# A change to a kernel

A Trainium2 kernel in raw Bass. Each change is traced through the code before it is run; then its result is given, and at the end why.

## The inputs

From the reference program:

~~~python
kernel_name = 'mk_rec_standalone_d1_rec_r8_1f0f46'
_drawn_inputs = setup_inputs
def setup_inputs(seed: int=0):
    np.random.seed(seed)
    _w = jnp.asarray
    def _rec_inputs():
        import jax
        import jax.numpy as jnp
        _rk = jax.random.key(seed)
        r_hist_items = -0.000161372 + 0.999968 * jax.random.normal(jax.random.fold_in(_rk, 1), (512, 200, 128), jnp.float32)
        r_hist_mask = jax.random.bernoulli(jax.random.fold_in(_rk, 2), 0.5013, (512, 200))
        r_hist_age_hours = jax.random.uniform(jax.random.fold_in(_rk, 3), (512, 200), jnp.float32, 0.0, 168)
        r_hist_popularity = jax.random.uniform(jax.random.fold_in(_rk, 4), (512, 200), jnp.float32, 0.0, 0.999999)
        return (r_hist_items, r_hist_mask, r_hist_age_hours, r_hist_popularity)
    r_hist_items, r_hist_mask, r_hist_age_hours, r_hist_popularity = _rec_inputs()
    def _L0_rec_setup():
        import jax, jax.numpy as jnp
        import numpy as np
        B, T, D = (512, 200, 128)
        K_SHORT = 5
        key = jax.random.key(seed)
        ks = jax.random.split(key, 8)
        hist_items = jax.random.normal(ks[0], (B, T, D), dtype=jnp.float32)
        hist_mask = jax.random.randint(ks[1], (B, T), 0, 2).astype(bool)
        hist_mask = hist_mask.at[:, 0].set(True)
        hist_age_hours = jax.random.uniform(ks[2], (B, T), dtype=jnp.float32) * 168.0
        hist_popularity = jax.random.uniform(ks[3], (B, T), dtype=jnp.float32)
        s = 1.0 / float(np.sqrt(D))
        Wq = jax.random.normal(ks[4], (D, D), dtype=jnp.float32) * s
        Wk = jax.random.normal(ks[5], (D, D), dtype=jnp.float32) * s
        Wv = jax.random.normal(ks[6], (D, D), dtype=jnp.float32) * s
        gate_w = jax.random.normal(ks[7], (1, 2), dtype=jnp.float32) * 0.5
        gate_b = jnp.zeros((1,), dtype=jnp.float32)
        ln_gamma = jnp.ones((D,), dtype=jnp.float32)
        ln_beta = jnp.zeros((D,), dtype=jnp.float32)
        decay_alpha = jnp.asarray(0.05, dtype=jnp.float32)
        return {'hist_items': hist_items, 'hist_mask': hist_mask, 'hist_age_hours': hist_age_hours, 'hist_popularity': hist_popularity, 'Wq': Wq, 'Wk': Wk, 'Wv': Wv, 'gate_w': gate_w, 'gate_b': gate_b, 'ln_gamma': ln_gamma, 'ln_beta': ln_beta, 'decay_alpha': decay_alpha}
    _L0_rec_all = _L0_rec_setup()
    _L0_rec_in = {k: v for k, v in _L0_rec_all.items() if k in ('Wq', 'Wk', 'Wv', 'gate_w', 'gate_b', 'ln_gamma', 'ln_beta', 'decay_alpha')}
    del _L0_rec_all
    return {'r_hist_items': r_hist_items, 'r_hist_mask': r_hist_mask, 'r_hist_age_hours': r_hist_age_hours, 'r_hist_popularity': r_hist_popularity, 'L0_rec_Wq': _L0_rec_in['Wq'], 'L0_rec_Wk': _L0_rec_in['Wk'], 'L0_rec_Wv': _L0_rec_in['Wv'], 'L0_rec_gate_w': _L0_rec_in['gate_w'], 'L0_rec_gate_b': _L0_rec_in['gate_b'], 'L0_rec_ln_gamma': _L0_rec_in['ln_gamma'], 'L0_rec_ln_beta': _L0_rec_in['ln_beta'], 'L0_rec_decay_alpha': _L0_rec_in['decay_alpha']}
def setup_inputs(seed=0):
    import zlib
    import numpy as np
    out = dict(_drawn_inputs(seed))
    spreads = {'L0_rec_ln_gamma': (1.0, 0.2), 'L0_rec_ln_beta': (0.0, 0.1)}
    factors = {'r_hist_popularity': 64.0, 'L0_rec_gate_w': 8.0}
    for name, (base, spread) in spreads.items():
        noise = np.random.default_rng([zlib.crc32(name.encode()), seed]).standard_normal(out[name].shape)
        drawn = base * np.exp(spread * noise) if base else spread * noise
        out[name] = jnp.asarray(drawn.astype(out[name].dtype))
    for name, factor in factors.items():
        out[name] = (out[name] * factor).astype(out[name].dtype)
    return out
~~~

## The kernel

This version passes the check below. Parts that the changes do not touch are left out, as marked.

~~~python
import concourse.bass as bass
from concourse import mybir
from concourse.alu_op_type import AluOpType as ALU
from contextlib import ExitStack
F32 = mybir.dt.float32
U8 = mybir.dt.uint8
I32 = mybir.dt.int32
U32 = mybir.dt.uint32
ACT = mybir.ActivationFunctionType
AX = mybir.AxisListType
NUSER, NITEM, D = 512, 200, 128
P = 128
LAST = 5
PU = 8
ROWS = NITEM // PU
TU = P // PU
NTILE = NUSER // TU
PAIR = 2
NPAIR = NTILE // PAIR
GP = 4
NGROUP = NPAIR // GP
SLOTS = GP * PAIR
PROWS = PAIR * ROWS
CG = 4
PUSERS = PAIR * TU
NPROD = (ROWS + 1) // 2
CUT = NPROD // 2
BIG = 3.0e38
SCALE = float(D) ** -0.5
DOTS = 14
VPROD = 4
GPROD = ROWS - DOTS - VPROD
GCHUNKS = ((0, GPROD // 2), (GPROD // 2, GPROD))
POOL_IDENT = 5
POOL_CONSTANTS = 17
def build(nc, items, mask, age, pop, Wq, Wk, Wv, gate_w, gate_b, gamma, beta, decay_alpha, out):
    items_t = items.rearrange("u t d -> (u t d)").rearrange("(g p n) -> g p n", p=P, n=ROWS * D)
    items_rows = items.rearrange("u t d -> (u t) d")
# ... lines 39 to 42 left out
    with ctx:
        def sb(name, shape, dt=F32):
            return ctx.enter_context(nc.sbuf_tensor(name, shape, dt))
        def bank(name):
            return ctx.enter_context(nc.psum_tensor(name, [P, 512], F32))
        def sem(name):
            return ctx.enter_context(nc.semaphore(name))
        x = sb("x", [P, SLOTS, ROWS * D])
        wq, wk, wv = sb("wq", [P, D]), sb("wk", [P, D]), sb("wv", [P, D])
        wqk, wv_t = sb("wqk", [P, D]), sb("wv_t", [P, D])
        ident = sb("ident", [P, P])
        ones = sb("ones", [P, 1])
        own = sb("own", [P, TU])
        fold = sb("fold", [P, 2, 3, TU])
        own_rows = sb("own_rows", [P, CG * 2, TU])
        spread = sb("spread", [P, 2, TU, PU])
        gam, bet = sb("gam", [P, D]), sb("bet", [P, D])
        gw, gb, da = sb("gw", [P, 2]), sb("gb", [P, 1]), sb("da", [P, 1])
        mask_p = sb("mask_p", [P, NTILE, ROWS], U8)
# ... lines 62 to 82 left out
        pblk = sb("pblk", [P, 2, PAIR, ROWS, TU])
        sums = sb("sums", [P, PAIR, 2 * D])
        cnt_rows = sb("cnt_rows", [P, NTILE])
        rcnt_rows = sb("rcnt_rows", [P, NTILE])
        mean_p = sb("mean_p", [P, PAIR * P])
        query = sb("query", [P, 2, PAIR, D])
        vprod = sb("vprod", [P, PAIR, VPROD * D])
        gprod = sb("gprod", [P, PAIR, GPROD * D])
        score = sb("score", [P, 2, PAIR, ROWS])
        kept = sb("kept", [P, PROWS])
        pmax = sb("pmax", [P, PAIR])
        umax = sb("umax", [PAIR, TU])
        nmax = sb("nmax", [PAIR, P])
        nmax_p = sb("nmax_p", [P, PAIR])
        ex = sb("ex", [P, PAIR, ROWS])
        wts = sb("wts", [P, PAIR, ROWS])
        wsum = sb("wsum", [P, GP * PAIR])
        wsum_blk = sb("wsum_blk", [P, GP * PAIR, TU])
        wx = sb("wx", [P, PAIR, 2 * D])
        rden = sb("rden", [P, 1])
        att, att_t = sb("att", [P, D]), sb("att_t", [P, D])
# ... lines 104 to 110 left out
        ps_chain = bank("ps_chain")
        ps_max = bank("ps_max")
        ps_wx = bank("ps_wx0"), bank("ps_wx1")
        ps_group = bank("ps_group")
        ps_fin = bank("ps_fin")
        c_mean = ps_chain[:, 256:512]
        c_query = ps_chain[:, 0:PAIR * D]
        x_loaded = [sem(f"x_loaded{i}") for i in range(SLOTS)]
        ld_weights, ld_mask_p = sem("ld_weights"), sem("ld_mask_p")
        ld_mask_u, ld_age_p, ld_users, ld_small = sem("ld_mask_u"), sem("ld_age_p"), sem("ld_users"), sem("ld_small")
# ... lines 121 to 129 left out
        sum_done, sum_copied = sem("sum_done"), sem("sum_copied")
        cnt_ready, cnt_spread, rcnt_rows_ready = sem("cnt_ready"), sem("cnt_spread"), sem("rcnt_rows_ready")
        mean_done, mean_copied = sem("mean_done"), sem("mean_copied")
        query_done, query_ready = sem("query_done"), sem("query_ready")
        vprod_ready, gprod_ready = sem("vprod_ready"), sem("gprod_ready")
        dots_done, vsums_done, gsums_done = sem("dots_done"), sem("vsums_done"), sem("gsums_done")
        kept_ready, pmax_ready, pmax_turned = sem("kept_ready"), sem("pmax_ready"), sem("pmax_turned")
        umax_ready, nmax_ready, nmax_turned = sem("umax_ready"), sem("nmax_ready"), sem("nmax_turned")
        nmax_copied = sem("nmax_copied")
        exp_done, wts_ready, pblk_ready = sem("exp_done"), sem("wts_ready"), sem("pblk_ready")
        wx_done, wx_copied, wx_folded = sem("wx_done"), sem("wx_copied"), sem("wx_folded")
        wsum_ready, den_done, rden_ready, att_ready = (
            sem("wsum_ready"), sem("den_done"), sem("rden_ready"), sem("att_ready"))
        att_turned, att_t_ready, long_done = sem("att_turned"), sem("att_t_ready"), sem("long_done")
# ... lines 144 to 146 left out
        pe_passed, pool_passed, dve_passed = sem("pe_passed"), sem("pool_passed"), sem("dve_passed")
        y_stored = sem("y_stored")
        block = ctx.enter_context(nc.Block())
        def steps(eng, step, last_step, first=0):
            for k in range(first, GP):
                step(0, k)
            with eng.Fori(1, NGROUP) as g:
                for k in range(GP):
                    step(g, k)
            for s in range(NPAIR, last_step + 1):
                step(s // GP, s % GP)
        def has(s, back, n=NPAIR):
            return not isinstance(s, int) or 0 <= s - back < n
# ... lines 160 to 171 left out
            def step(g, k):
                s = g * GP + k
                for t in range(PAIR):
                    if has(s, GP):
                        sp.wait_ge(wx_done, (s - GP) * PAIR + t + 1)
                    load(s, k, t)
# ... lines 178 to 194 left out
        def _(pool):
            made = [0]
            def link(ins):
                made[0] += 1
                ins.then_inc(pool_setup, 1)
                pool.wait_ge(pool_setup, made[0])
            def select(ap, op, pattern, base, mult, fill):
                link(nc.gpsimd.affine_select(out=ap, in_=ap, compare_op=op, fill=fill, base=base,
                                             pattern=pattern, channel_multiplier=mult))
            def build_mblk(s, k):
                for t in range(PAIR):
# ... lines 206 to 208 left out
                    nc.gpsimd.tensor_tensor(mblk[:, k % 2, t, :, :], own[:, :].unsqueeze(1).broadcast_to([P, ROWS, TU]),
                                            m.unsqueeze(2).broadcast_to([P, ROWS, TU]), ALU.mult).then_inc(mblk_ready, 1)
            def build_pblk(s, k):
                for t in range(PAIR):
                    pool.wait_ge(wts_ready, s * PAIR + t + 1)
                    if has(s, 2):
                        pool.wait_ge(wx_done, (s - 2) * PAIR + t + 1)
                    nc.gpsimd.tensor_tensor(pblk[:, k % 2, t, :, :], own[:, :].unsqueeze(1).broadcast_to([P, ROWS, TU]),
                                            wts[:, t, :].unsqueeze(2).broadcast_to([P, ROWS, TU]), ALU.mult
                                            ).then_inc(pblk_ready, 1)
            def products(s, k, t):
                pool.wait_ge(query_ready, s + 1)
                if has(s, 1):
                    pool.wait_ge(gsums_done, (s - 1) * PAIR + t + 1)
                r0 = DOTS + VPROD
                for a, b in GCHUNKS:
                    nc.gpsimd.tensor_tensor(gprod[:, t, a * D:b * D].rearrange("p (r d) -> p r d", d=D),
                                            rows((k % GP) * PAIR + t, r0 + a, r0 + b),
                                            query[:, k % 2, t, :].unsqueeze(1).broadcast_to([P, b - a, D]),
                                            ALU.mult).then_inc(gprod_ready, 1)
            def inverse_deviation(q):
                pool.wait_ge(var_ready, q + 1)
                nc.gpsimd.tensor_tensor(rstd[:, :], vare[:, :], half[:, :], ALU.pow).then_inc(rstd_ready, 1)
# ... lines 232 to 236 left out
            link(nc.gpsimd.tensor_copy(own_rows[:, :, :], own[:, :].unsqueeze(1).broadcast_to([P, CG * 2, TU])))
            pool.wait_ge(mask_ready, 1)
            build_mblk(0, 0)
            link(nc.gpsimd.memset(fold[:, :, :, :].rearrange("p a t u -> p (a t u)"), 0.0))
            for c in range(CG):
                select(fold[:, :, 1, :], ALU.not_equal, [[-TU, 2], [-1, TU]], -32 * c, 1, 1.0)
            for rr in range(2):
                link(nc.gpsimd.tensor_copy(spread[:, rr, :, :], fold[:, rr, 1, :].unsqueeze(2)
                                           .broadcast_to([P, TU, PU])))
            link(nc.gpsimd.iota(pos[:, :], [[1, NITEM]], base=0, channel_multiplier=0,
                                allow_small_or_imprecise_dtypes=True))
            link(nc.gpsimd.iota(user0[:, :], [[NITEM * P, NGROUP]], base=0, channel_multiplier=NITEM,
# ... lines 249 to 251 left out
            def gather(g):
                if has(g, 1):
                    pool.wait_ge(short_part, g * LAST)
                nc.gpsimd.tensor_copy(group_row[:, :], first_row[:, bass.ds(g, 1)]).then_inc(row_copied, 1)
                pool.wait_ge(row_copied, g + 1)
                pool.sem_inc(pool_passed, 1)
                nc.gpsimd.indirect_dma_start(
                    out=taken[:, :, :].rearrange("p i d -> p (i d)"), out_offset=None, in_=items_rows,
                    in_offset=bass.IndirectOffsetOnAxis(ap=group_row[:, :], axis=0)).then_inc(gathered, 16)
            def step(g, k):
                s = g * GP + k
                if has(s, 0) and has(s, 1):
                    build_mblk(s, k)
                if k == 1 and has(s, 0):
                    gather(g)
                if has(s, 1):
                    for t in range(PAIR):
                        products(s - 1, k - 1, t)
                if has(s, 2):
                    build_pblk(s - 2, k)
                if k == 3 and has(g, 1, NGROUP):
                    inverse_deviation(g - 1)
            pool.wait_ge(rows_ready, 1)
            steps(pool, step, NPAIR + 3)
            assert made[0] == POOL_CONSTANTS
        @block.tensor
        def _(pe):
            def sum_rows(dst, blk, i, k, t, ms=range(NPROD)):
                for m in ms:
                    n = min(2, ROWS - 2 * m)
                    c = 32 * (m % CG)
                    ins = nc.tensor.matmul(dst[c:c + n * TU, 0:n * D],
                                           blk[:, k % 2, t, 2 * m:2 * m + n, :].rearrange("p r u -> p (r u)"),
                                           x[:, i + t, 2 * m * D:(2 * m + n) * D],
                                           start=(m < CG), stop=(m >= NPROD - CG))
                return ins
            def mean_rows(src, t):
                for rr in range(2):
                    ins = nc.tensor.matmul(c_mean[:, t * P:(t + 1) * P], src[:, t, rr * D:(rr + 1) * D],
                                           spread[:, rr, :, :].rearrange("p u c -> p (u c)"),
                                           start=(rr == 0), stop=(rr == 1))
                return ins
            def fold_rows(dst, src):
                for t in range(PAIR):
                    for rr in range(2):
                        ins = nc.tensor.matmul(dst, fold[:, rr, 1 - t:3 - t, :].rearrange("p t u -> p (t u)"),
                                               src[:, t, rr * D:(rr + 1) * D], start=(t + rr == 0), stop=(t + rr == 2))
                return ins
            def masked_sums(s, g, k, t, ms=range(NPROD)):
                if ms[0] == 0:
                    pe.wait_ge(x_loaded[k * PAIR + t], g * 16 + 16)
                    pe.wait_ge(mblk_ready, s * PAIR + t + 1)
                    if has(s, 1):
                        pe.wait_ge(sum_copied, (s - 1) * PAIR + t + 1)
                ins = sum_rows(ps_sum[t], mblk, k * PAIR, k, t, ms)
                if ms[-1] == NPROD - 1:
                    ins.then_inc(sum_done, 1)
            def weighted_sums(s, k, t):
                pe.wait_ge(pblk_ready, s * PAIR + t + 1)
                if has(s, 1):
                    pe.wait_ge(wx_copied, (s - 1) * PAIR + t + 1)
                sum_rows(ps_wx[t], pblk, (k % GP) * PAIR, k, t).then_inc(wx_done, 1)
            def step(g, k):
                s = g * GP + k
                if has(s, 0):
                    masked_sums(s, g, k, 0)
                if has(s, 2):
                    pe.wait_ge(pmax_ready, s - 1)
                    if has(s, 3):
                        pe.wait_ge(exp_done, s - 2)
                    nc.tensor.transpose(ps_max[0:PAIR, 0:P], pmax[:, :], ident[:, :]).then_inc(pmax_turned, 1)
                if has(s, 0):
                    masked_sums(s, g, k, 1, range(CUT))
                if has(s, 2):
                    pe.wait_ge(nmax_ready, s - 1)
                    pe.sem_inc(pe_passed, 1)
                    nc.tensor.transpose(ps_max[:, P:P + PAIR], nmax[:, :], ident[0:PAIR, 0:PAIR]).then_inc(nmax_turned, 1)
                if has(s, 0):
                    masked_sums(s, g, k, 1, range(CUT, NPROD))
                if has(s, 3):
                    pe.wait_ge(wx_copied, (s - 2) * PAIR)
                    if k == 3 and has(g, 1):
                        pe.wait_ge(att_ready, g)
                    c = 32 * ((k - 3) % GP)
                    fold_rows(ps_group[c:c + PUSERS, 0:D], wx).then_inc(wx_folded, 1)
                if k == 2 and has(g, 1, NGROUP):
                    pe.wait_ge(wsum_ready, g)
                    nc.tensor.matmul(ps_fin[:, 0:1], wsum_blk[:, :, :].rearrange("p t u -> p (t u)"), ones[:, :],
                                     start=True, stop=True).then_inc(den_done, 1)
                if k == 3 and has(g, 1, NGROUP):
                    pe.wait_ge(att_t_ready, g)
                    nc.tensor.matmul(ps_fin[:, 256:384], att_t[:, :], wv_t[:, :], start=True, stop=True
                                     ).then_inc(long_done, 1)
                if has(s, 0):
                    if has(s, 1):
                        pe.wait_ge(query_ready, s)
                    for t in range(PAIR):
                        pe.wait_ge(sum_copied, s * PAIR + t + 1)
                        ins = mean_rows(sums, t)
                    ins.then_inc(mean_done, 1)
                if has(s, 2):
                    weighted_sums(s - 2, k - 2, 0)
                if has(s, 0):
                    pe.wait_ge(mean_copied, s + 1)
                    for t in range(PAIR):
                        ins = nc.tensor.matmul(c_query[:, t * D:(t + 1) * D], mean_p[:, t * P:(t + 1) * P], wqk[:, :],
                                               start=True, stop=True)
                    ins.then_inc(query_done, 1)
                if has(s, 2):
                    weighted_sums(s - 2, k - 2, 1)
                if k == 2 and has(g, 1, NGROUP):
                    pe.wait_ge(att_ready, g)
                    nc.tensor.transpose(ps_fin[:, 128:256], att[:, :], ident[:, :]).then_inc(att_turned, 1)
            pe.wait_ge(ld_weights, 48)
            pe.wait_ge(pool_setup, POOL_IDENT)
            nc.tensor.matmul(ps_fin[:, 0:D], wq[:, :], wk[:, :], start=True, stop=True)
            nc.tensor.transpose(ps_fin[:, 128:256], wv[:, :], ident[:, :]).then_inc(wqk_done, 1)
            pe.wait_ge(pool_setup, POOL_CONSTANTS)
            pe.wait_ge(wqk_ready, 2)
            pe.wait_ge(cnt_ready, 1)
# ... lines 372 to 375 left out
        def _(act):
            def sum_products(s, k, t, which, a, b):
# ... lines 378 to 382 left out
                if which == "g":
                    act.wait_ge(gprod_ready, (s * PAIR + t) * len(GCHUNKS) + (1 if b <= GCHUNKS[0][1] else 2))
                for r in range(a, b):
                    src = prod[:, t, r * D:(r + 1) * D]
                    ins = nc.scalar.activation(src, src, ACT.Copy, accum_out=score[:, k % 2, t, r0 + r:r0 + r + 1])
                if b == n:
                    ins.then_inc(vsums_done if which == "v" else gsums_done, 1)
            def copy_sums(s, t):
                act.wait_ge(sum_done, s * PAIR + t + 1)
                nc.scalar.activation(sums[:, t, :], ps_sum[t][:, 0:2 * D], ACT.Copy,
                                     scale=rcnt_rows[:, bass.ds(s * PAIR + t, 1)]).then_inc(sum_copied, 1)
            def step(g, k):
                s = g * GP + k
                if has(s, 1):
                    sum_products(s - 1, k - 1, 0, "v", 0, VPROD)
                if has(s, 3):
                    if has(s, 4):
                        act.wait_ge(wx_folded, s - 3)
                    for t in range(PAIR):
                        act.wait_ge(wx_done, (s - 3) * PAIR + t + 1)
                        nc.scalar.activation(wx[:, t, :], ps_wx[t][:, 0:2 * D], ACT.Copy).then_inc(wx_copied, 1)
                if has(s, 0):
                    if has(s, 1):
                        act.wait_ge(mean_done, s)
                    copy_sums(s, 0)
                if has(s, 2):
                    act.wait_ge(nmax_turned, s - 1)
                    nc.scalar.activation(nmax_p[:, :], ps_max[:, P:P + PAIR], ACT.Copy).then_inc(nmax_copied, 1)
                    act.wait_ge(nmax_copied, s - 1)
                    for t in range(PAIR):
                        ins = nc.scalar.activation(ex[:, t, :], kept[:, t * ROWS:(t + 1) * ROWS], ACT.Exp,
                                                   bias=nmax_p[:, t:t + 1])
                    ins.then_inc(exp_done, 1)
                if has(s, 0):
                    copy_sums(s, 1)
                if has(s, 1):
                    sum_products(s - 1, k - 1, 1, "v", 0, VPROD)
                if has(s, 0):
                    act.wait_ge(mean_done, s + 1)
                    nc.scalar.activation(mean_p[:, :], c_mean, ACT.Copy).then_inc(mean_copied, 1)
                if has(s, 1):
                    sum_products(s - 1, k - 1, 0, "g", 0, GCHUNKS[0][1])
                    sum_products(s - 1, k - 1, 0, "g", GCHUNKS[0][1], GPROD)
                if has(s, 0):
                    act.wait_ge(query_done, s + 1)
                    if has(s, 2):
                        act.wait_ge(dots_done, (s - 1) * PAIR)
                        act.wait_ge(gprod_ready, (s - 1) * PAIR * len(GCHUNKS))
                    nc.scalar.activation(query[:, k % 2, :, :].rearrange("p t d -> p (t d)"), c_query, ACT.Copy
                                         ).then_inc(query_ready, 1)
                if has(s, 1):
                    sum_products(s - 1, k - 1, 1, "g", 0, GCHUNKS[0][1])
                    sum_products(s - 1, k - 1, 1, "g", GCHUNKS[0][1], GPROD)
            act.wait_ge(sp_exp_in, 1)
            nc.scalar.activation(soft[:, 1:2], soft[:, 0:1], ACT.Exp).then_inc(sp_exp, 1)
            act.wait_ge(sp_ln_in, 1)
            nc.scalar.activation(soft[:, 3:4], soft[:, 2:3], ACT.Ln).then_inc(sp_ln, 1)
            act.wait_ge(rcnt_rows_ready, 1)
            step(0, 0)
            act.wait_ge(gate_in, 1)
            nc.scalar.activation(st[:, 12:14, :], st[:, 10:12, :], ACT.Exp).then_inc(gate_exp, 1)
            act.wait_ge(alpha_ready, 1)
            act.wait_ge(ld_age_p, 16)
            nc.scalar.activation(decay[:, :], age_p[:, :], ACT.Exp, scale=soft[:, 5:6]).then_inc(decay_exp, 1)
            steps(act, step, NPAIR + 2, first=1)
        @block.vector
        def _(dve):
            made = [0]
            def link(ins):
                made[0] += 1
                ins.then_inc(dve_setup, 1)
                dve.wait_ge(dve_setup, made[0])
            V = nc.vector
# ... lines 456 to 484 left out
            def setup_masked_decay():
                dve.wait_ge(mask_ready, 1)
                mp = mask_f[:, :, :].rearrange("p g r -> p (g r)")
                link(V.tensor_scalar(hide[:, :], mp, -1.0, BIG, ALU.add, ALU.mult))
                dve.wait_ge(decay_exp, 1)
                link(V.scalar_tensor_tensor(out=decay[:, :], in0=decay[:, :], scalar=1e-12, in1=mp,
                                            op0=ALU.add, op1=ALU.mult))
# ... lines 492 to 539 left out
            def user_max(s):
                dve.wait_ge(pmax_turned, s + 1)
                V.tensor_reduce(umax[:, :], ps_max[0:PAIR, 0:P].rearrange("t (u c) -> t u c", c=PU), AX.X, ALU.max
                                ).then_inc(umax_ready, 1)
                dve.wait_ge(umax_ready, s + 1)
                V.tensor_scalar(nmax[:, :].rearrange("t (u c) -> t u c", c=PU),
                                umax[:, :].unsqueeze(2).broadcast_to([PAIR, TU, PU]), -1.0, None, ALU.mult
                                ).then_inc(nmax_ready, 1)
            def weights(s, k):
                dve.wait_ge(exp_done, s + 1)
                if has(s, 1):
                    dve.wait_ge(pblk_ready, s * PAIR)
                for t in range(PAIR):
                    i = (k % GP) * PAIR + t
                    V.scalar_tensor_tensor(out=wts[:, t, :], in0=ex[:, t, :], scalar=1.0,
                                           in1=decay[:, bass.ds(s * PROWS + t * ROWS, ROWS)],
                                           op0=ALU.mult, op1=ALU.mult, accum_out=wsum[:, i:i + 1]).then_inc(wts_ready, 1)
            def products(s, k, t):
                dve.wait_ge(query_ready, s + 1)
                if has(s, 1):
                    dve.wait_ge(vsums_done, (s - 1) * PAIR + t + 1)
                V.tensor_tensor(vprod[:, t, :].rearrange("p (r d) -> p r d", d=D),
                                rows((k % GP) * PAIR + t, DOTS, DOTS + VPROD),
                                query[:, k % 2, t, :].unsqueeze(1).broadcast_to([P, VPROD, D]),
                                ALU.mult).then_inc(vprod_ready, 1)
            def dots(s, k, t, a, b):
                for r in range(a, b):
                    ins = V.scalar_tensor_tensor(out=junk_v[:, t, r, :], in0=x[:, (k % GP) * PAIR + t, r * D:(r + 1) * D],
                                                 scalar=1.0, in1=query[:, k % 2, t, :], op0=ALU.mult, op1=ALU.mult,
                                                 accum_out=score[:, k % 2, t, r:r + 1])
                if a < b == DOTS:
                    ins.then_inc(dots_done, 1)
            def finish_att(g):
                dve.wait_ge(den_done, g)
                V.reciprocal(rden[:, :], ps_fin[:, 0:1]).then_inc(rden_ready, 1)
                dve.wait_ge(rden_ready, g)
                dve.wait_ge(wx_folded, g * GP)
                V.tensor_scalar(att[:, :], ps_group[:, 0:D], rden[:, :], None, ALU.mult).then_inc(att_ready, 1)
# ... lines 578 to 596 left out
            def finish_scale(g):
                dve.wait_ge(norm_ready, g)
                V.tensor_tensor(y1[:, :], y0[:, :], gam[:, :], ALU.mult).then_inc(scaled_ready, 1)
            def finish_shift(g):
                dve.wait_ge(scaled_ready, g)
                V.tensor_tensor(y[:, bass.ds(g - 1, 1), :].rearrange("p q d -> p (q d)"), y1[:, :], bet[:, :], ALU.add
                                ).then_inc(y_ready, 1)
            def step(g, k):
                s = g * GP + k
                fin = has(g, 1, NGROUP)
                if has(s, 1):
                    products(s - 1, k - 1, 0)
                    products(s - 1, k - 1, 1)
                if has(s, 2):
                    mask_and_max(s - 2, k)
                if k == 3 and fin:
                    dve.wait_ge(att_turned, g)
                    V.tensor_copy(att_t[:, :], ps_fin[:, 128:256]).then_inc(att_t_ready, 1)
                if has(s, 1):
                    dots(s - 1, k - 1, 0, 0, 3)
                if has(s, 2):
                    user_max(s - 2)
                if has(s, 1):
                    dots(s - 1, k - 1, 0, 3, 10)
                if has(s, 2):
                    weights(s - 2, k - 2)
                if k == 1 and fin:
                    dve.wait_ge(wts_ready, (s - 1) * PAIR)
                    V.tensor_tensor(wsum_blk[:, :, :], own[:, :].unsqueeze(1).broadcast_to([P, GP * PAIR, TU]),
                                    wsum[:, :].unsqueeze(2).broadcast_to([P, GP * PAIR, TU]), ALU.mult
                                    ).then_inc(wsum_ready, 1)
                if k == 0 and fin:
                    for i in range(LAST):
                        short_term(g - 1, i)
                        if has(s, 1):
                            dots(s - 1, k - 1, 0, 10 + i, min(11 + i, DOTS))
                elif k == 2 and fin:
                    finish_att(g)
                    dots(s - 1, k - 1, 0, 10, DOTS) if has(s, 1) else None
                elif k == 3 and fin:
                    for i, part in enumerate((finish_user, finish_stats, finish_moments, finish_variance)):
                        part(g)
                        if has(s, 1):
                            dots(s - 1, k - 1, 0, 10 + i, min(11 + i, DOTS))
                elif has(s, 1):
                    dots(s - 1, k - 1, 0, 10, DOTS)
                if k == 3 and fin:
                    if has(s, 1):
                        dots(s - 1, k - 1, 1, 0, DOTS - 6)
                    for i, part in enumerate((finish_centre, finish_scale, finish_shift)):
                        part(g)
                        if has(s, 1):
                            dots(s - 1, k - 1, 1, DOTS - 6 + 2 * i, DOTS - 4 + 2 * i)
                elif has(s, 1):
                    dots(s - 1, k - 1, 1, 0, DOTS)
            setup_early()
            setup_decay()
            setup_gate()
            step(0, 0)
            step(0, 1)
            setup_masked_decay()
            setup_last_weights()
            steps(dve, step, NPAIR + 3, first=2)
    return nc
def kernel(**inputs):
# ... lines 662 to 668 left out
    for name in names:
        a = _np.ascontiguousarray(inputs[name])
        arrays[f"in_{name}_dram"] = a
        args.append(nc.dram_tensor(f"in_{name}_dram", a.shape, mybir.dt.from_np(a.dtype), kind="ExternalInput").ap())
    out = nc.dram_tensor("out_dram", (NUSER, D), F32, kind="ExternalOutput").ap()
# ... lines 674 to 677 left out
~~~

## The check

Each version is built for the chip and then run in the instruction-level simulator with its race detector on. The run must end, and the outputs must be finite and agree with the reference within bounds. A version can fail by a data race, a semaphore race, a deadlock, NaN or inf, wrong values, a read of memory that it has not written, or a refusal by the build. The simulator fills memory that was never written with NaN and refuses most reads of bytes that still belong to an earlier tile.

## Change 1, to the kernel above

~~~diff
--- before.py
+++ after.py
@@ -25,6 +25,7 @@
 PUSERS = PAIR * TU
 NPROD = (ROWS + 1) // 2
 CUT = NPROD // 2
+CUT_SUMS, CUT_MEAN = 5, 10
 BIG = 3.0e38
 SCALE = float(D) ** -0.5
 DOTS = 14
@@ -32,7 +33,7 @@
 GPROD = ROWS - DOTS - VPROD
 GCHUNKS = ((0, GPROD // 2), (GPROD // 2, GPROD))
 POOL_IDENT = 5
-POOL_CONSTANTS = 17
+POOL_CONSTANTS = 15
 def build(nc, items, mask, age, pop, Wq, Wk, Wv, gate_w, gate_b, gamma, beta, decay_alpha, out):
     items_t = items.rearrange("u t d -> (u t d)").rearrange("(g p n) -> g p n", p=P, n=ROWS * D)
     items_rows = items.rearrange("u t d -> (u t) d")
@@ -55,7 +56,6 @@
         own = sb("own", [P, TU])
         fold = sb("fold", [P, 2, 3, TU])
         own_rows = sb("own_rows", [P, CG * 2, TU])
-        spread = sb("spread", [P, 2, TU, PU])
         gam, bet = sb("gam", [P, D]), sb("bet", [P, D])
         gw, gb, da = sb("gw", [P, 2]), sb("gb", [P, 1]), sb("da", [P, 1])
         mask_p = sb("mask_p", [P, NTILE, ROWS], U8)
@@ -84,7 +84,7 @@
         sums = sb("sums", [P, PAIR, 2 * D])
         cnt_rows = sb("cnt_rows", [P, NTILE])
         rcnt_rows = sb("rcnt_rows", [P, NTILE])
-        mean_p = sb("mean_p", [P, PAIR * P])
+        mean = sb("mean", [P, PAIR, TU])
         query = sb("query", [P, 2, PAIR, D])
         vprod = sb("vprod", [P, PAIR, VPROD * D])
         gprod = sb("gprod", [P, PAIR, GPROD * D])
@@ -113,8 +113,8 @@
         ps_wx = bank("ps_wx0"), bank("ps_wx1")
         ps_group = bank("ps_group")
         ps_fin = bank("ps_fin")
-        c_mean = ps_chain[:, 256:512]
-        c_query = ps_chain[:, 0:PAIR * D]
+        c_mean = ps_chain[:, 256:256 + TU]
+        c_query = ps_chain[:, 0:D]
         x_loaded = [sem(f"x_loaded{i}") for i in range(SLOTS)]
         ld_weights, ld_mask_p = sem("ld_weights"), sem("ld_mask_p")
         ld_mask_u, ld_age_p, ld_users, ld_small = sem("ld_mask_u"), sem("ld_age_p"), sem("ld_users"), sem("ld_small")
@@ -217,7 +217,7 @@
                                             wts[:, t, :].unsqueeze(2).broadcast_to([P, ROWS, TU]), ALU.mult
                                             ).then_inc(pblk_ready, 1)
             def products(s, k, t):
-                pool.wait_ge(query_ready, s + 1)
+                pool.wait_ge(query_ready, s * PAIR + t + 1)
                 if has(s, 1):
                     pool.wait_ge(gsums_done, (s - 1) * PAIR + t + 1)
                 r0 = DOTS + VPROD
@@ -240,9 +240,6 @@
             link(nc.gpsimd.memset(fold[:, :, :, :].rearrange("p a t u -> p (a t u)"), 0.0))
             for c in range(CG):
                 select(fold[:, :, 1, :], ALU.not_equal, [[-TU, 2], [-1, TU]], -32 * c, 1, 1.0)
-            for rr in range(2):
-                link(nc.gpsimd.tensor_copy(spread[:, rr, :, :], fold[:, rr, 1, :].unsqueeze(2)
-                                           .broadcast_to([P, TU, PU])))
             link(nc.gpsimd.iota(pos[:, :], [[1, NITEM]], base=0, channel_multiplier=0,
                                 allow_small_or_imprecise_dtypes=True))
             link(nc.gpsimd.iota(user0[:, :], [[NITEM * P, NGROUP]], base=0, channel_multiplier=NITEM,
@@ -260,19 +257,20 @@
                     in_offset=bass.IndirectOffsetOnAxis(ap=group_row[:, :], axis=0)).then_inc(gathered, 16)
             def step(g, k):
                 s = g * GP + k
+                if has(s, 2):
+                    products(s - 2, k - 2, 1)
                 if has(s, 0) and has(s, 1):
                     build_mblk(s, k)
                 if k == 1 and has(s, 0):
                     gather(g)
                 if has(s, 1):
-                    for t in range(PAIR):
-                        products(s - 1, k - 1, t)
+                    products(s - 1, k - 1, 0)
                 if has(s, 2):
-                    build_pblk(s - 2, k)
-                if k == 3 and has(g, 1, NGROUP):
-                    inverse_deviation(g - 1)
+                    build_pblk(s - 2, k - 2)
+                if k == 0 and has(g, 2, NGROUP):
+                    inverse_deviation(g - 2)
             pool.wait_ge(rows_ready, 1)
-            steps(pool, step, NPAIR + 3)
+            steps(pool, step, NPAIR + 4)
             assert made[0] == POOL_CONSTANTS
         @block.tensor
         def _(pe):
@@ -285,12 +283,18 @@
                                            x[:, i + t, 2 * m * D:(2 * m + n) * D],
                                            start=(m < CG), stop=(m >= NPROD - CG))
                 return ins
-            def mean_rows(src, t):
+            def make_mean(s, t):
+                pe.wait_ge(sum_copied, s * PAIR + t + 1)
+                if t > 0 or has(s, 1):
+                    pe.wait_ge(query_ready, s * PAIR + t)
                 for rr in range(2):
-                    ins = nc.tensor.matmul(c_mean[:, t * P:(t + 1) * P], src[:, t, rr * D:(rr + 1) * D],
-                                           spread[:, rr, :, :].rearrange("p u c -> p (u c)"),
+                    ins = nc.tensor.matmul(c_mean, sums[:, t, rr * D:(rr + 1) * D], fold[:, rr, 1, :],
                                            start=(rr == 0), stop=(rr == 1))
-                return ins
+                ins.then_inc(mean_done, 1)
+            def make_query(s, t):
+                pe.wait_ge(mean_copied, s * PAIR + t + 1)
+                nc.tensor.matmul(c_query, mean[:, t, :].unsqueeze(2).broadcast_to([P, TU, PU]), wqk[:, :],
+                                 start=True, stop=True).then_inc(query_done, 1)
             def fold_rows(dst, src):
                 for t in range(PAIR):
                     for rr in range(2):
@@ -306,59 +310,58 @@
                 ins = sum_rows(ps_sum[t], mblk, k * PAIR, k, t, ms)
                 if ms[-1] == NPROD - 1:
                     ins.then_inc(sum_done, 1)
-            def weighted_sums(s, k, t):
-                pe.wait_ge(pblk_ready, s * PAIR + t + 1)
-                if has(s, 1):
-                    pe.wait_ge(wx_copied, (s - 1) * PAIR + t + 1)
-                sum_rows(ps_wx[t], pblk, (k % GP) * PAIR, k, t).then_inc(wx_done, 1)
+            def weighted_sums(s, k, t, ms=range(NPROD)):
+                if ms[0] == 0:
+                    pe.wait_ge(pblk_ready, s * PAIR + t + 1)
+                    if has(s, 1):
+                        pe.wait_ge(wx_copied, (s - 1) * PAIR + t + 1)
+                ins = sum_rows(ps_wx[t], pblk, (k % GP) * PAIR, k, t, ms)
+                if ms[-1] == NPROD - 1:
+                    ins.then_inc(wx_done, 1)
+            def turn_max(s):
+                pe.wait_ge(pmax_ready, s + 1)
+                if has(s, 1):
+                    pe.wait_ge(exp_done, s)
+                nc.tensor.transpose(ps_max[0:PAIR, 0:P], pmax[:, :], ident[:, :]).then_inc(pmax_turned, 1)
+            def turn_user_max(s):
+                pe.wait_ge(nmax_ready, s + 1)
+                pe.sem_inc(pe_passed, 1)
+                nc.tensor.transpose(ps_max[:, P:P + PAIR], nmax[:, :], ident[0:PAIR, 0:PAIR]).then_inc(nmax_turned, 1)
             def step(g, k):
                 s = g * GP + k
-                if has(s, 0):
-                    masked_sums(s, g, k, 0)
-                if has(s, 2):
-                    pe.wait_ge(pmax_ready, s - 1)
-                    if has(s, 3):
-                        pe.wait_ge(exp_done, s - 2)
-                    nc.tensor.transpose(ps_max[0:PAIR, 0:P], pmax[:, :], ident[:, :]).then_inc(pmax_turned, 1)
-                if has(s, 0):
-                    masked_sums(s, g, k, 1, range(CUT))
-                if has(s, 2):
-                    pe.wait_ge(nmax_ready, s - 1)
-                    pe.sem_inc(pe_passed, 1)
-                    nc.tensor.transpose(ps_max[:, P:P + PAIR], nmax[:, :], ident[0:PAIR, 0:PAIR]).then_inc(nmax_turned, 1)
-                if has(s, 0):
-                    masked_sums(s, g, k, 1, range(CUT, NPROD))
-                if has(s, 3):
-                    pe.wait_ge(wx_copied, (s - 2) * PAIR)
-                    if k == 3 and has(g, 1):
-                        pe.wait_ge(att_ready, g)
-                    c = 32 * ((k - 3) % GP)
-                    fold_rows(ps_group[c:c + PUSERS, 0:D], wx).then_inc(wx_folded, 1)
-                if k == 2 and has(g, 1, NGROUP):
-                    pe.wait_ge(wsum_ready, g)
-                    nc.tensor.matmul(ps_fin[:, 0:1], wsum_blk[:, :, :].rearrange("p t u -> p (t u)"), ones[:, :],
-                                     start=True, stop=True).then_inc(den_done, 1)
-                if k == 3 and has(g, 1, NGROUP):
-                    pe.wait_ge(att_t_ready, g)
-                    nc.tensor.matmul(ps_fin[:, 256:384], att_t[:, :], wv_t[:, :], start=True, stop=True
-                                     ).then_inc(long_done, 1)
-                if has(s, 0):
-                    if has(s, 1):
-                        pe.wait_ge(query_ready, s)
-                    for t in range(PAIR):
-                        pe.wait_ge(sum_copied, s * PAIR + t + 1)
-                        ins = mean_rows(sums, t)
-                    ins.then_inc(mean_done, 1)
-                if has(s, 2):
-                    weighted_sums(s - 2, k - 2, 0)
-                if has(s, 0):
-                    pe.wait_ge(mean_copied, s + 1)
-                    for t in range(PAIR):
-                        ins = nc.tensor.matmul(c_query[:, t * D:(t + 1) * D], mean_p[:, t * P:(t + 1) * P], wqk[:, :],
-                                               start=True, stop=True)
-                    ins.then_inc(query_done, 1)
-                if has(s, 2):
-                    weighted_sums(s - 2, k - 2, 1)
+                for t in range(PAIR):
+                    if has(s, 0):
+                        masked_sums(s, g, k, t, range(CUT))
+                    if t == 1 and has(s, 1):
+                        turn_max(s - 1)
+                    if has(s, 0):
+                        masked_sums(s, g, k, t, range(CUT, NPROD))
+                    if has(s, 2):
+                        weighted_sums(s - 2, k - 2, t, range(CUT_SUMS))
+                    if t == 1 and has(s, 1):
+                        turn_user_max(s - 1)
+                    if has(s, 0):
+                        make_mean(s, t)
+                    if has(s, 2):
+                        weighted_sums(s - 2, k - 2, t, range(CUT_SUMS, CUT_MEAN))
+                    if has(s, 0):
+                        make_query(s, t)
+                    if has(s, 2):
+                        weighted_sums(s - 2, k - 2, t, range(CUT_MEAN, NPROD))
+                    if t == 0 and has(s, 3):
+                        pe.wait_ge(wx_copied, (s - 2) * PAIR)
+                        if k == 3 and has(g, 1):
+                            pe.wait_ge(att_ready, g)
+                        c = 32 * ((k - 3) % GP)
+                        fold_rows(ps_group[c:c + PUSERS, 0:D], wx).then_inc(wx_folded, 1)
+                    if t == 0 and k == 2 and has(g, 1, NGROUP):
+                        pe.wait_ge(wsum_ready, g)
+                        nc.tensor.matmul(ps_fin[:, 0:1], wsum_blk[:, :, :].rearrange("p t u -> p (t u)"), ones[:, :],
+                                         start=True, stop=True).then_inc(den_done, 1)
+                    if t == 0 and k == 3 and has(g, 1, NGROUP):
+                        pe.wait_ge(att_t_ready, g)
+                        nc.tensor.matmul(ps_fin[:, 256:384], att_t[:, :], wv_t[:, :], start=True, stop=True
+                                         ).then_inc(long_done, 1)
                 if k == 2 and has(g, 1, NGROUP):
                     pe.wait_ge(att_ready, g)
                     nc.tensor.transpose(ps_fin[:, 128:256], att[:, :], ident[:, :]).then_inc(att_turned, 1)
@@ -389,50 +392,66 @@
                     ins.then_inc(vsums_done if which == "v" else gsums_done, 1)
             def copy_sums(s, t):
                 act.wait_ge(sum_done, s * PAIR + t + 1)
+                if has(s, 1):
+                    act.wait_ge(mean_done, (s - 1) * PAIR + t + 1)
                 nc.scalar.activation(sums[:, t, :], ps_sum[t][:, 0:2 * D], ACT.Copy,
                                      scale=rcnt_rows[:, bass.ds(s * PAIR + t, 1)]).then_inc(sum_copied, 1)
+            def copy_weighted(s, t):
+                if t == 0 and has(s, 1):
+                    act.wait_ge(wx_folded, s)
+                act.wait_ge(wx_done, s * PAIR + t + 1)
+                nc.scalar.activation(wx[:, t, :], ps_wx[t][:, 0:2 * D], ACT.Copy).then_inc(wx_copied, 1)
+            def copy_mean(s, t):
+                act.wait_ge(mean_done, s * PAIR + t + 1)
+                nc.scalar.activation(mean[:, t, :], c_mean, ACT.Copy).then_inc(mean_copied, 1)
+            def copy_query(s, k, t):
+                act.wait_ge(query_done, s * PAIR + t + 1)
+                if has(s, 2):
+                    act.wait_ge(dots_done, (s - 2) * PAIR + t + 1)
+                    act.wait_ge(gprod_ready, ((s - 2) * PAIR + t + 1) * len(GCHUNKS))
+                nc.scalar.activation(query[:, k % 2, t, :], c_query, ACT.Copy).then_inc(query_ready, 1)
+            def exponentials(s):
+                act.wait_ge(nmax_turned, s + 1)
+                nc.scalar.activation(nmax_p[:, :], ps_max[:, P:P + PAIR], ACT.Copy).then_inc(nmax_copied, 1)
+                act.wait_ge(nmax_copied, s + 1)
+                for t in range(PAIR):
+                    ins = nc.scalar.activation(ex[:, t, :], kept[:, t * ROWS:(t + 1) * ROWS], ACT.Exp,
+                                               bias=nmax_p[:, t:t + 1])
+                ins.then_inc(exp_done, 1)
             def step(g, k):
                 s = g * GP + k
-                if has(s, 1):
-                    sum_products(s - 1, k - 1, 0, "v", 0, VPROD)
-                if has(s, 3):
-                    if has(s, 4):
-                        act.wait_ge(wx_folded, s - 3)
-                    for t in range(PAIR):
-                        act.wait_ge(wx_done, (s - 3) * PAIR + t + 1)
-                        nc.scalar.activation(wx[:, t, :], ps_wx[t][:, 0:2 * D], ACT.Copy).then_inc(wx_copied, 1)
-                if has(s, 0):
-                    if has(s, 1):
-                        act.wait_ge(mean_done, s)
-                    copy_sums(s, 0)
-                if has(s, 2):
-                    act.wait_ge(nmax_turned, s - 1)
-                    nc.scalar.activation(nmax_p[:, :], ps_max[:, P:P + PAIR], ACT.Copy).then_inc(nmax_copied, 1)
-                    act.wait_ge(nmax_copied, s - 1)
-                    for t in range(PAIR):
-                        ins = nc.scalar.activation(ex[:, t, :], kept[:, t * ROWS:(t + 1) * ROWS], ACT.Exp,
-                                                   bias=nmax_p[:, t:t + 1])
-                    ins.then_inc(exp_done, 1)
-                if has(s, 0):
-                    copy_sums(s, 1)
+                g0, g1 = GCHUNKS[0][1], GPROD
                 if has(s, 1):
                     sum_products(s - 1, k - 1, 1, "v", 0, VPROD)
                 if has(s, 0):
-                    act.wait_ge(mean_done, s + 1)
-                    nc.scalar.activation(mean_p[:, :], c_mean, ACT.Copy).then_inc(mean_copied, 1)
-                if has(s, 1):
-                    sum_products(s - 1, k - 1, 0, "g", 0, GCHUNKS[0][1])
-                    sum_products(s - 1, k - 1, 0, "g", GCHUNKS[0][1], GPROD)
+                    copy_sums(s, 0)
+                if has(s, 1):
+                    sum_products(s - 1, k - 1, 1, "g", 0, g0 - 1)
                 if has(s, 0):
-                    act.wait_ge(query_done, s + 1)
-                    if has(s, 2):
-                        act.wait_ge(dots_done, (s - 1) * PAIR)
-                        act.wait_ge(gprod_ready, (s - 1) * PAIR * len(GCHUNKS))
-                    nc.scalar.activation(query[:, k % 2, :, :].rearrange("p t d -> p (t d)"), c_query, ACT.Copy
-                                         ).then_inc(query_ready, 1)
-                if has(s, 1):
-                    sum_products(s - 1, k - 1, 1, "g", 0, GCHUNKS[0][1])
-                    sum_products(s - 1, k - 1, 1, "g", GCHUNKS[0][1], GPROD)
+                    copy_mean(s, 0)
+                if has(s, 1):
+                    sum_products(s - 1, k - 1, 1, "g", g0 - 1, g0)
+                    sum_products(s - 1, k - 1, 1, "g", g0, g0 + 1)
+                if has(s, 0):
+                    copy_query(s, k, 0)
+                if has(s, 1):
+                    sum_products(s - 1, k - 1, 1, "g", g0 + 1, g1)
+                if has(s, 2):
+                    copy_weighted(s - 2, 0)
+                if has(s, 0):
+                    sum_products(s, k, 0, "v", 0, VPROD)
+                    copy_sums(s, 1)
+                if has(s, 1):
+                    exponentials(s - 1)
+                if has(s, 0):
+                    sum_products(s, k, 0, "g", 0, 1)
+                    copy_mean(s, 1)
+                    sum_products(s, k, 0, "g", 1, g0)
+                    copy_query(s, k, 1)
+                if has(s, 2):
+                    copy_weighted(s - 2, 1)
+                if has(s, 0):
+                    sum_products(s, k, 0, "g", g0, g1)
             act.wait_ge(sp_exp_in, 1)
             nc.scalar.activation(soft[:, 1:2], soft[:, 0:1], ACT.Exp).then_inc(sp_exp, 1)
             act.wait_ge(sp_ln_in, 1)
@@ -444,7 +463,7 @@
             act.wait_ge(alpha_ready, 1)
             act.wait_ge(ld_age_p, 16)
             nc.scalar.activation(decay[:, :], age_p[:, :], ACT.Exp, scale=soft[:, 5:6]).then_inc(decay_exp, 1)
-            steps(act, step, NPAIR + 2, first=1)
+            steps(act, step, NPAIR + 1, first=1)
         @block.vector
         def _(dve):
             made = [0]
@@ -555,7 +574,7 @@
                                            in1=decay[:, bass.ds(s * PROWS + t * ROWS, ROWS)],
                                            op0=ALU.mult, op1=ALU.mult, accum_out=wsum[:, i:i + 1]).then_inc(wts_ready, 1)
             def products(s, k, t):
-                dve.wait_ge(query_ready, s + 1)
+                dve.wait_ge(query_ready, s * PAIR + t + 1)
                 if has(s, 1):
                     dve.wait_ge(vsums_done, (s - 1) * PAIR + t + 1)
                 V.tensor_tensor(vprod[:, t, :].rearrange("p (r d) -> p r d", d=D),
@@ -604,57 +623,48 @@
             def step(g, k):
                 s = g * GP + k
                 fin = has(g, 1, NGROUP)
-                if has(s, 1):
-                    products(s - 1, k - 1, 0)
+                old, new = has(s, 1), has(s, 0)
+                if old:
                     products(s - 1, k - 1, 1)
-                if has(s, 2):
-                    mask_and_max(s - 2, k)
-                if k == 3 and fin:
-                    dve.wait_ge(att_turned, g)
-                    V.tensor_copy(att_t[:, :], ps_fin[:, 128:256]).then_inc(att_t_ready, 1)
-                if has(s, 1):
-                    dots(s - 1, k - 1, 0, 0, 3)
-                if has(s, 2):
-                    user_max(s - 2)
-                if has(s, 1):
-                    dots(s - 1, k - 1, 0, 3, 10)
-                if has(s, 2):
-                    weights(s - 2, k - 2)
+                for i in range(DOTS):
+                    if old:
+                        dots(s - 1, k - 1, 1, i, i + 1)
+                    if i < LAST and k == 0 and fin:
+                        short_term(g - 1, i)
+                    if i == 4 and k == 2 and fin:
+                        finish_att(g)
+                    if i == 0 and k == 3 and fin:
+                        dve.wait_ge(att_turned, g)
+                        V.tensor_copy(att_t[:, :], ps_fin[:, 128:256]).then_inc(att_t_ready, 1)
+                if new:
+                    products(s, k, 0)
+                    dots(s, k, 0, 0, 2)
+                if old:
+                    mask_and_max(s - 1, k - 1)
+                if new:
+                    dots(s, k, 0, 2, 6)
+                if old:
+                    user_max(s - 1)
                 if k == 1 and fin:
                     dve.wait_ge(wts_ready, (s - 1) * PAIR)
                     V.tensor_tensor(wsum_blk[:, :, :], own[:, :].unsqueeze(1).broadcast_to([P, GP * PAIR, TU]),
                                     wsum[:, :].unsqueeze(2).broadcast_to([P, GP * PAIR, TU]), ALU.mult
                                     ).then_inc(wsum_ready, 1)
-                if k == 0 and fin:
-                    for i in range(LAST):
-                        short_term(g - 1, i)
-                        if has(s, 1):
-                            dots(s - 1, k - 1, 0, 10 + i, min(11 + i, DOTS))
-                elif k == 2 and fin:
-                    finish_att(g)
-                    dots(s - 1, k - 1, 0, 10, DOTS) if has(s, 1) else None
-                elif k == 3 and fin:
-                    for i, part in enumerate((finish_user, finish_stats, finish_moments, finish_variance)):
-                        part(g)
-                        if has(s, 1):
-                            dots(s - 1, k - 1, 0, 10 + i, min(11 + i, DOTS))
-                elif has(s, 1):
-                    dots(s - 1, k - 1, 0, 10, DOTS)
-                if k == 3 and fin:
-                    if has(s, 1):
-                        dots(s - 1, k - 1, 1, 0, DOTS - 6)
-                    for i, part in enumerate((finish_centre, finish_scale, finish_shift)):
-                        part(g)
-                        if has(s, 1):
-                            dots(s - 1, k - 1, 1, DOTS - 6 + 2 * i, DOTS - 4 + 2 * i)
-                elif has(s, 1):
-                    dots(s - 1, k - 1, 1, 0, DOTS)
+                parts = (finish_user, finish_stats, finish_moments, finish_variance, None,
+                         finish_centre, finish_scale, finish_shift) if k == 3 and fin else ()
+                for i in range(6, DOTS):
+                    if i - 6 < len(parts) and parts[i - 6]:
+                        parts[i - 6](g)
+                    if i == 11 and old:
+                        weights(s - 1, k - 1)
+                    if new:
+                        dots(s, k, 0, i, i + 1)
             setup_early()
             setup_decay()
             setup_gate()
             step(0, 0)
+            setup_masked_decay()
             step(0, 1)
-            setup_masked_decay()
             setup_last_weights()
             steps(dve, step, NPAIR + 3, first=2)
     return nc
~~~

### Trace

1. The diff, in order.
   - Constants: `CUT_SUMS, CUT_MEAN = 5, 10`; `POOL_CONSTANTS` goes from 17 to 15.
   - Buffers: `spread` goes; `mean_p` becomes `mean [P, PAIR, TU]`; in bank `ps_chain`, `c_mean` is columns 256:272 and `c_query` 0:128.
   - Pool: `products` waits on a per-half `query_ready`; two copies go; `step` is reordered with `build_pblk(s - 2, k - 2)`; `inverse_deviation(g - 2)` moves to `k == 0` under `has(g, 2, NGROUP)`; the last step becomes NPAIR + 4.
   - PE: `make_mean`, `make_query`, `turn_max` and `turn_user_max` are new; `weighted_sums` is split; `step` is a loop over t.
   - ACT: `copy_sums` gains a `mean_done` wait; there are new helpers and a new order; the last step becomes NPAIR + 1.
   - DVE: a per-half query wait, a reordered `step`, and `setup_masked_decay` placed between steps 0 and 1.

2. Pool constants. Each `link` adds one. The removed loop made two links, and 17 - 2 = 15. `fold` is now read directly by `make_mean`, and PE waits `pool_setup, POOL_CONSTANTS` before its steps. Closed.

3. Sizes. NTILE = 512/16 = 32, NPAIR = 16, NGROUP = 4. SBUF use shrinks.

4. Does sharing `ps_chain` between halves collide? `make_mean(s, t)` waits `query_ready >= 2s + t`, so every earlier query has been copied out. `make_query` waits `mean_copied >= 2s + t + 1`, so ACT has read the mean. For s = 0, t = 1 the wait is 1; for s = 5, t = 0 it is 10; for s = 15, t = 1 it is 31. The Trainium skill's PSUM page says that a starting matmul clears the bank's written-bits and not its data. The two matmuls of a mean are adjacent, and a query is one matmul. No group is broken.

5. Shapes. `c_mean` is [128, 16], from stationary `sums` [128, 128] and moving `fold[:, rr, 1, :]` [128, 16]. `make_query` has a stationary operand [128, 16, 8] with a zero innermost step, 128 columns in all, against `wqk` [128, 128]. The engine's 128-column size is kept; how the builder treats the zero step is not printed. A small doubt remains.

6. Overwrites of `sums`, `mean` and `query`. `copy_sums(s, t)` waits `mean_done >= 2(s - 1) + t + 1`. `mean[:, t]` is rewritten after `mean_done(s, t)`, which follows an earlier `query_done` on PE. `copy_query(s, k, t)` waits `dots_done >= 2(s - 2) + t + 1` and the matching `gprod_ready`. The DVE order of dots and the Pool order of products are (0,0), (0,1), (1,0), and so on, so these counts name the right half. Closed.

7. Max chain. `turn_max(s)` waits `pmax_ready >= s + 1` and `exp_done >= s`; `turn_user_max(s)` waits `nmax_ready >= s + 1`. DVE runs `user_max(s - 1)` before `weights(s - 1)` in step s, and ACT's `exponentials(s - 1)` falls between them. `mask_and_max` is left out; its new arguments (s - 1, k - 1) keep the slot parity of (s - 2, k). Nothing printed fails.

8. Softmax denominator. At k = 1, s = 4g + 1, the `wsum_blk` operation precedes `weights(s - 1, k - 1)` at i = 11, so slot 0 is not overwritten early. Pair 4g - 1 was weighted at k = 0, through index (-1 % 4) = 3. Closed.

9. Start-up. ACT's `step(0, 0)` now also waits for `vprod_ready` and `gprod_ready` of pair 0 before the gate exponential. DVE makes that product after `setup_gate()`, and Pool's steps wait `rows_ready`. Whether `setup_gate` waits `gate_exp`, and where `rows_ready` is raised, is in lines left out. A hang is possible there and not shown.

10. `inverse_deviation`. The guard is `if k == 0 and has(g, 2, NGROUP): inverse_deviation(g - 2)`. `has` returns `not isinstance(s, int) or 0 <= s - back < n`. In `steps`, group 0 passes the Python integer 0, and `has(0, 2, 4)` is false. Then `eng.Fori(1, NGROUP)` passes a loop value that is not an int, so `has` is true with no range test. Question: is that sound for g = 1?
    - Trip g = 1, k = 0 calls `inverse_deviation(-1)`. Its wait is `var_ready >= q + 1 = 0`, met at once.
    - Trips g = 2 and 3 call q = 0 and 1, with waits 1 and 2.
    - The tail, s = 16, calls q = 2; s = 20 (g = 5, k = 0; `has(5, 2, 4)` tests 3) calls q = 3.
    That is five calls for four groups. The removed form `has(g, 1, NGROUP)` gave q = 0, 1, 2 in the loop and 3 in the tail, four calls, since g - 1 is never negative there.

11. What the extra call reads. It computes `rstd = vare ** half` at Pool step s = 4. Who has written `vare` by then? `finish_variance` is named for it and, by the printed DVE step, runs only at `k == 3 and fin`, first at s = 7. Its body is left out, as is any set-up of `vare`. The wait for `var_ready >= 0` orders nothing. On the printed lines `vare` still holds the NaN fill; if the read is let through, `rstd` becomes NaN and `rstd_ready` becomes 1.

12. Does the NaN get overwritten before use? The call for q = 0 waits `var_ready >= 1`, available in DVE step 7, but Pool issues it at step 8 after `build_pblk(6)`, which waits `wts_ready` for pair 6. On DVE, `parts[5]`, `finish_centre`, stands at i = 11 ahead of `weights(6)` in that same iteration. A correct count would therefore make DVE wait for Pool and Pool for DVE. The spurious increment would satisfy a wait for `rstd_ready >= 1` instead, and the first group would be normalised with the NaN. The wait itself is in a left-out line. Every later group would likewise consume the preceding group's value.

13. Other loop guards. `has(s, 4)` no longer appears in the loop; `has(s, 3)`, `has(s, 2)` and `has(g, 1)` are sound from s = 4 and g = 1. Only `has(g, 2, ...)` reaches below zero.

14. Weighing. The unguarded call at g = 1 happens on every schedule and precedes the end-of-group work. If its read of never-written SBUF is let through, its result is NaN. A start-up hang in hidden lines ranks second, and the cycle of step 12 is masked by the extra increment. The forecast is NaN arising in `rstd` and reaching the output.

Verdict before the run: it produces NaN or inf (chance of passing: 4 in 100).

### Result

The version was refused by the build.

~~~text
AssertionError: matmul: the stationary operand (lhsT) lowers to [[32, 128], [1, 16], [0, 8]], which must be a [K, M] pattern with exactly one free dimension (got 3 dims including the partition dim); slice or rearrange lhsT so its free dims merge (the compiler back end: "RHS AP can only have one free dimension")
  line 377, in _: steps(pe, step, NPAIR + 3)
  line 152, in steps: step(0, k)
  line 348, in step: make_query(s, t)
  line 296, in make_query: nc.tensor.matmul(c_query, mean[:, t, :].unsqueeze(2).broadcast_to([P, TU, PU]), wqk[:, :],
~~~

## Trying a fix

The message refuses `make_query`: stationary `mean[:, t, :].unsqueeze(2).broadcast_to([P, TU, PU])` lowers to partition [32, 128], then [1, 16] and [0, 8]. A step of 1 over 16 and a step of 0 over 8 cannot merge, so lhsT has two free dimensions. The change set this off by narrowing `mean_p` to `mean`. A repair can store the 8 copies contiguously; the copy into `mean` can write them, leaving `spread` removed. Separately, steps 10 to 12 find `inverse_deviation(-1)` in trip 1 and a cycle behind it. A repair that keeps DVE's order must call q = 0 after `products(6, 2, 1)`, which ACT needs, and before `build_pblk(6, 2)`. Moving that product to the end of the preceding Pool step keeps Pool's order and lets `has(g, 1, NGROUP)` guard the call at k == 3.

~~~diff
--- before.py
+++ after.py
@@ -85,5 +85,5 @@
         cnt_rows = sb("cnt_rows", [P, NTILE])
         rcnt_rows = sb("rcnt_rows", [P, NTILE])
-        mean = sb("mean", [P, PAIR, TU])
+        mean = sb("mean", [P, PAIR, TU, PU])
         query = sb("query", [P, 2, PAIR, D])
         vprod = sb("vprod", [P, PAIR, VPROD * D])
@@ -258,6 +258,4 @@
             def step(g, k):
                 s = g * GP + k
-                if has(s, 2):
-                    products(s - 2, k - 2, 1)
                 if has(s, 0) and has(s, 1):
                     build_mblk(s, k)
@@ -268,8 +266,10 @@
                 if has(s, 2):
                     build_pblk(s - 2, k - 2)
-                if k == 0 and has(g, 2, NGROUP):
-                    inverse_deviation(g - 2)
+                if has(s, 1):
+                    products(s - 1, k - 1, 1)
+                if k == 3 and has(g, 1, NGROUP):
+                    inverse_deviation(g - 1)
             pool.wait_ge(rows_ready, 1)
-            steps(pool, step, NPAIR + 4)
+            steps(pool, step, NPAIR + 3)
             assert made[0] == POOL_CONSTANTS
         @block.tensor
@@ -294,5 +294,5 @@
             def make_query(s, t):
                 pe.wait_ge(mean_copied, s * PAIR + t + 1)
-                nc.tensor.matmul(c_query, mean[:, t, :].unsqueeze(2).broadcast_to([P, TU, PU]), wqk[:, :],
+                nc.tensor.matmul(c_query, mean[:, t, :, :].rearrange("p u c -> p (u c)"), wqk[:, :],
                                  start=True, stop=True).then_inc(query_done, 1)
             def fold_rows(dst, src):
@@ -404,5 +404,6 @@
             def copy_mean(s, t):
                 act.wait_ge(mean_done, s * PAIR + t + 1)
-                nc.scalar.activation(mean[:, t, :], c_mean, ACT.Copy).then_inc(mean_copied, 1)
+                nc.scalar.activation(mean[:, t, :, :], c_mean.unsqueeze(2).broadcast_to([P, TU, PU]), ACT.Copy
+                                     ).then_inc(mean_copied, 1)
             def copy_query(s, k, t):
                 act.wait_ge(query_done, s * PAIR + t + 1)
~~~

The stationary operand becomes one run of 128 elements, and `mean` takes 1 KiB per partition, as `mean_p` did. The deviation is computed at steps 7, 11, 15 and 19, four calls, each released by `finish_variance` before DVE reaches `finish_centre`. The zero-step read of PSUM by ACT is new. The larger risk is the start-up order: left-out lines of `setup_gate`, `rows_ready` and `mask_and_max` may likely hold a cycle or a race that the refusal hid. Chance of passing: 66 in 100.

The patched version failed with a data race.

~~~text
RaceCondition: Single-core race (core 0)
WRITE(wsum) without proper synchronization with prior op READ(wsum) which is DVE instruction #247, but this WRITE is only synchronized with DVE instructions through #246.
Prior Instruction I-2371 : DVE TensorTensor wait:S[wts_ready]>=R[DVE_tmp_2269] out=[dt.float32@wsum_blk_set:[[128, 128], [1, 128]]] in=[dt.float32@own_set:[[16, 128], [0, 8], [1, 16]], dt.float32@wsum_set:[[8, 128], [1, 8], [0, 16]]] op=AluOpType.mult  update:S[wsum_ready]++1
[cut]
~~~

### A second try, on top of the first

The refusal is gone, and the run went past start-up; a race that the refusal hid now shows. The prior operation, I-2371, is the `wsum_blk` product, which reads all 8 columns of `wsum` at k == 1 as DVE instruction #247. The write is ordered only after #246. It is `weights(s - 1, k - 1)` at i == 11, which writes column (0 % 4) * 2 + 0 = 0 through `accum_out`. Before the change, `weights(s - 2, k - 2)` wrote that column one step later, at k == 2. The change moved it into the reading step, where `exp_done`, `pblk_ready` and the self-waits count nothing at or after #247. DVE can wait for `wsum_ready`, raised once per group, to reach g before that write. Only k == 1 reads `wsum`, so one wait there serves all later writes.

~~~diff
--- before.py
+++ after.py
@@ -658,4 +658,6 @@
                         parts[i - 6](g)
                     if i == 11 and old:
+                        if k == 1 and fin:
+                            dve.wait_ge(wsum_ready, g)
                         weights(s - 1, k - 1)
                     if new:
~~~

The product of group g raises `wsum_ready` to g earlier in the same DVE step, so the new wait orders the read before the write and adds no dependence on another engine. Count g holds in the loop and in the tail. The remaining risk is a second same-engine or slot race further on, chiefly around the reordered dots, `finish_centre` and left-out lines of `mask_and_max`, or a stall at the first k == 3, which the run likely had not reached. Chance of passing: 73 in 100.

The patched version passed the check.

The patched version passed the check and was not run on a chip. The stored repetition cures the refusal and the wait on `wsum_ready` cures the race. Five `dots` instructions already ran on DVE's in-order queue between the product and that write, so the wait supplies an order that the check asks for; no run shows the fault on a chip. The first gives up reading a narrow `mean` directly; no printed line needs another mend. Try 1's `build_pblk(6, 2)` is `build_pblk(6, -2)` at step 8. Its cycle, and so the move of `inverse_deviation`, guesses at left-out lines, and no run tested that hunk alone.

## Why change 1 failed

The message itself gives the deciding rule: the free dimensions of a stationary operand must merge into one. These two would merge only if the outer step equalled the inner step times the inner count, and 0 × 8 is not 1. Before the change, `spread` materialised the repetition. The second fault's rule is that the check takes no order from DVE's queue for a write after a read. Before the change, `user_max` of the next step raised `umax_ready` after the `wsum_blk` product and waited for it before the write to `wsum`; now `user_max` stands ahead of the product.

On a chip. The build refuses this version, so no program exists and nothing reaches a chip.

The trace in hindsight. Step 5 went wrong. It wrote down the operand as [128, 16, 8] "with a zero innermost step", counted 128 columns, and left "a small doubt" without reducing the pattern to step and count pairs. The removed `mean_p[:, t * P:(t + 1) * P]` had one free dimension.

Step 14 ranked run-time faults without that doubt, although a refusal precedes any run.

Step 8 has the program order right but closed too early. `wts_ready` orders the `wsum_blk` product after the earlier weights; only DVE program order put it before the later `weights`, and the run of try 1 failed on exactly that.

Steps 10 and 11 count the printed calls correctly: the extra one has q = -1, whose wait is for 0. That NaN follows was not run and rests on left-out bodies. Step 12's cycle under a correct count was not run either; the patched version avoids the order that it describes.

Step 13 overlooks the unchanged `has(s, GP)` in SP's `step`. GP is 4 and s - 4 is not negative from s = 4, so that step's conclusion stands.

To carry over. When a change feeds a matmul's stationary operand through `unsqueeze` and `broadcast_to`, write its step and count pairs and test whether the free dimensions merge into one; a zero step inside a unit step does not. When it moves a write into the step of an earlier read, name the wait or explicit drain between them, even on one engine.
